# A change to a kernel

A Trainium2 kernel in raw Bass. Each change is traced through the code before it is run; then its result is given, and at the end why.

## The inputs

From the reference program:

~~~python
kernel_name = 'mk_hybrid_d2_jaxref_r8_0c78fb'
~~~

The reference program's inputs, by name, type and shape:

~~~text
L0_attn_a_x: float32 [4, 512, 128]
L0_attn_a_Wq: float32 [4, 128, 128]
L0_attn_a_Wk: float32 [4, 128, 128]
L0_attn_a_Wv: float32 [4, 128, 128]
L0_attn_a_Wo: float32 [4, 128, 128]
L0_attn_a_bo: float32 [4, 128]
L0_attn_a_ln1_g: float32 [4, 128]
L0_attn_a_ln1_b: float32 [4, 128]
L0_attn_a_W1: float32 [4, 128, 512]
L0_attn_a_b1: float32 [4, 512]
L0_attn_a_W2: float32 [4, 512, 128]
L0_attn_a_b2: float32 [4, 128]
L0_attn_a_ln2_g: float32 [4, 128]
L0_attn_a_ln2_b: float32 [4, 128]
L0_attn_b_w_attn: float32 [128, 384]
L0_attn_b_w_proj: float32 [128, 128]
L0_attn_b_embk: float32 [128, 8]
L0_attn_b_embv: float32 [128, 8]
L0_ffn_Wg: float32 [128, 8]
L0_ffn_bg: float32 [8]
L0_ffn_We: float32 [8, 128, 128]
L0_ffn_be: float32 [8, 128]
L1_attn_a_Wq: float32 [128, 128]
L1_attn_a_bq: float32 [128]
L1_attn_a_Wk: float32 [128, 128]
L1_attn_a_bk: float32 [128]
L1_attn_a_Wv: float32 [128, 128]
L1_attn_a_bv: float32 [128]
L1_attn_a_Wo: float32 [128, 128]
L1_attn_a_bo: float32 [128]
L1_attn_a_rel_k_emb: float32 [257, 8]
L1_attn_a_rel_v_emb: float32 [257, 8]
L1_attn_b_Wq: float32 [128, 128]
L1_attn_b_bq: float32 [128]
L1_attn_b_Wk: float32 [128, 128]
L1_attn_b_bk: float32 [128]
L1_attn_b_Wv: float32 [128, 128]
L1_attn_b_bv: float32 [128]
L1_attn_b_k_kernel: float32 [128, 256]
L1_attn_b_k_D: float32 [128]
L1_attn_b_ssm_kernel: float32 [128, 256]
L1_attn_b_D: float32 [128]
L1_attn_b_Wo: float32 [128, 128]
L1_attn_b_bo: float32 [128]
L1_ffn_wqkv: float32 [2, 128, 1536]
L1_ffn_q_scale: float32 [2, 64]
L1_ffn_k_scale: float32 [2, 64]
L1_ffn_wo: float32 [2, 512, 128]
L1_ffn_ln_g: float32 [2, 128]
L1_ffn_ln_b: float32 [2, 128]
L1_ffn_w1: float32 [2, 128, 682]
L1_ffn_b1: float32 [2, 682]
L1_ffn_w2: float32 [2, 341, 128]
L1_ffn_b2: float32 [2, 128]
~~~

## The kernel

This version passes the check below. Parts that the changes do not touch are left out, as marked.

~~~python
from contextlib import ExitStack
import concourse.bass as bass
from concourse import mybir
F32 = mybir.dt.float32
F32R = mybir.dt.float32r
ALU = mybir.AluOpType
ACT = mybir.ActivationFunctionType
AX = mybir.AxisListType
P = 128
C = 4
T = 512
NT = T // P
# ... lines 13 to 18 left out
HEADS_R, D_R, QG = 16, 8, 8
GROUPS = T // QG
TILES = C * GROUPS
CHUNKS = TILES // 4
BATCH = 16
BATCHES = TILES // BATCH
# ... lines 25 to 32 left out
DEPTH_W, HEADS_W, D_W, WIN = 2, 8, 64, 64
PAIRS = HEADS_W // 2
# ... lines 35 to 38 left out
    at, out = 0, {}
# ... lines 40 to 48 left out
WORK_W, LOW = 23328, 16168
# ... lines 50 to 54 left out
WW, WW_W = columns([
# ... lines 56 to 63 left out
    def __init__(self, kind, n, k, load, stream, norm, updated, shift, affine, rotations, weighed, c=0, w=0, i=0, half=0, which=0, conv=0,
                 x="", pt=0, hp=0, src="", via="", dst="", gain=None, table=None, name="", u=0, tile=None):
        self.kind, self.n, self.k = kind, n, k
        self.load, self.stream, self.norm, self.shift = load, stream, norm, shift
        self.updated = updated
        self.affine, self.rotations, self.weighed = affine, rotations, weighed
        self.c, self.w, self.i = c, w, i
        self.half, self.which, self.conv = half, which, conv
        self.x, self.pt, self.hp = x, pt, hp
        self.src, self.via, self.dst = src, via, dst
# ... lines 74 to 113 left out
def make_plan():
    plan, seen, released = [], {}, []
    banks, before, newest = [], [], [-1] * BANKS
    state = {"tile": 0, "stream": 0, "load": -1, "pool": range(BANKS)}
    lane_norm, lane_shift, lane_stream = [-1] * C, [-1] * C, [0] * C
    def add(kind, load=None, **more):
        n = seen.get(kind, 0)
        seen[kind] = n + 1
        lane = more.get("c", 0)
        if kind == "norm_mean":
            lane_norm[lane] += 1
        if kind == "shift":
            lane_shift[lane] += 1
        step = Step(kind, n, state["tile"], load=state["load"] if load is None else load, stream=state["stream"],
                    norm=lane_norm[lane], updated=tuple(lane_stream),
                    shift=lane_shift[lane], affine=seen.get("affine", 0),
                    rotations=seen.get("w_add", 0), weighed=seen.get("w_weigh", 0), **more)
        if kind == "norm_scale" and more["gain"]:
            seen["affine"] = seen.get("affine", 0) + 1
        if kind == "core":
            step.tile = tuple(newest)
        for name, a, b in LAST_READ.get(kind, ()):
            b_ = min(HELD if kind in ("a_values", "w_values") else state["pool"], key=lambda one: (newest[one], one))
            banks.append(b_)
            before.append(newest[b_])
            newest[b_] = len(released)
            released.append((name, state["stream"] + 1 if name == "stream_done" else a * n + b))
        state["tile"] += len(LAST_READ.get(kind, ()))
        if kind in ("enter", "a_out", "a_mlp_down", "expert_out", "r_out", "w_out", "w_mlp", "h_out", "fold"):
            state["stream"] += 1
            lane_stream[lane] = state["stream"]
        plan.append(step)
        return step
    def weights():
        state["load"] += 1
        add("weights", name=LOADS[state["load"]])
    def norm(**how):
# ... lines 151 to 154 left out
    def stage_a():
# ... lines 156 to 159 left out
        for layer in range(DEPTH_A):
# ... lines 161 to 163 left out
            for i in range(C * NT + 3):
                c, w = divmod(i, NT)
                if i == 0 and layer == 0:
# ... lines 167 to 169 left out
                if i == 0 and layer == 0:
# ... lines 171 to 179 left out
                if layer and i == 0:
                    add("norm_scale", c=2, **first)
                    add("norm_mean", c=3, **first)
                if layer and i == 1:
                    add("norm_scale", c=3, **first)
                if w == 3 and 1 <= c:
                    add("norm_mean", c=c - 1, **second)
                if w == 0 and 2 <= c:
                    add("norm_scale", c=c - 2, **second)
# ... lines 189 to 195 left out
                if i < C * NT:
                    add("a_weigh", c=c, w=w, i=i)
# ... lines 198 to 209 left out
            add("norm_scale", c=3, **second)
            down(0)
            down(1)
            if layer < DEPTH_A - 1:
                weights()
                if layer == 0:
                    add("tables", which=0)
                first["via"] = "stream"
                add("norm_mean", c=0, **first)
                third = up(2)
                add("norm_scale", c=0, **first)
# ... lines 221 to 227 left out
                add("norm_scale", c=1, **first)
# ... lines 229 to 236 left out
    def stage_e():
        weights()
        norm(src="outer", via="stream", dst="normed", gain=None, table=None)
        if seen.get("gate", 0) == 0:
            add("r_tables", which=0)
        add("gate")
        if seen["gate"] == 2:
            add("tables", which=1)
        for part in range(2 * C + 1):
# ... lines 246 to 250 left out
            if part == 2 * C - 1 and seen["gate"] == 2:
# ... lines 252 to 254 left out
    def stage_r(which):
        weights()
        norm(src="outer", via="stream", dst="normed", gain=None, table=None)
        for c in range(C):
            add("r_project", c=c, which=which)
        add("core", which=which)
        for c in range(C):
            add("r_out", c=c, which=which)
# ... lines 263 to 271 stand in the diff
            state["pool"] = SHORT
            items = [(c, x, pt) for c in range(C) for pt in range(PAIRS) for x in ("q", "k")]
            slot, newest_in = [], {}
            for r, (c, x, pt) in enumerate(items):
                slot.append(next(one for one in ((c - 1) % C, c) if not slot or one != slot[-1]))
            def rotate(r):
                c, x, pt = items[r]
                add("w_rotate", c=c, x=x, pt=pt, which=slot[r])
            def length(r):
                c, x, pt = items[r]
                add("w_length", c=c, x=x, pt=pt, which=slot[r], i=r - newest_in.get(slot[r], r - C))
                newest_in[slot[r]] = r
            def scale(r):
                c, x, pt = items[r]
                add("w_scale", c=c, x=x, pt=pt, which=slot[r])
            def added(r):
                c, x, pt = items[r]
                add("w_add", c=c, x=x, pt=pt, which=slot[r])
            lane_items, lane_pairs = 2 * PAIRS, PAIRS * NT // 2
            for j in range(lane_items + 3):
                if j >= 3:
                    scale(j - 3)
                if j < lane_items:
                    rotate(j)
# ... lines 296 to 301 stand in the diff
            pairs = [(c, i, hp) for c in range(C) for hp in range(PAIRS) for i in range(0, NT, 2)]
            first, held = seen.get("w_scores", 0), None
            for j in range(len(pairs) + 3):
                c, at = divmod(j, lane_pairs)
                r = lane_items + j
                if lane_items <= r - 1 < C * lane_items:
# ... lines 308 to 311 left out
                if r < C * lane_items:
# ... lines 313 to 321 left out
                        add("w_heads", c=lane, hp=hp, tile=held)
                if r < C * lane_items:
                    length(r)
                if lane_items <= r - 2 < C * lane_items:
                    scale(r - 2)
# ... lines 327 to 332 stand in the diff
                    lane, i, hp = pairs[j - 1]
                    add("w_turn", c=lane, i=i, hp=hp)
                if c and at == 2:
                    add("w_out", c=c - 1)
                if 0 < c < C and at == 2:
                    add("shift", c=c - 1, via="stream")
                if 0 < c < C and at == 4:
                    add("norm_mean", c=c - 1, **of_shifted)
# ... lines 341 to 346 stand in the diff
            add("w_mlp", c=1)
# ... lines 348 to 354 stand in the diff
                add("shift", c=2, via="stream")
                add("shift", c=3, via="stream")
            else:
                add("w_mlp", c=2)
                add("w_mlp", c=3)
        for c in range(C):
            add("fold", c=c)
    def stage_h():
        weights()
        add("h_kernels")
        norm(src="outer", via="stream", dst="normed", gain=None, table=None)
        for c in range(C):
            add("h_project", c=c)
        for conv in range(2):
            for c in range(C):
                add("h_turn", c=c, conv=conv)
                add("h_forward", c=c, conv=conv)
# ... lines 372 to 378 left out
    norm(src="outer", via="stream", dst="inner", gain=None, table=None)
# ... lines 380 to 384 left out
    norm(src="outer", via="stream", dst="inner", gain=None, table=None)
    stage_w()
    stage_h()
    norm(src="outer", via="stream", dst="inner", gain=None, table=None)
# ... lines 389 to 392 left out
class Tile:
    def __init__(self, which, G):
        self.which, self.G, self.g = which, G, G % BATCH
        self.at = which * TILES + G
# ... lines 397 to 401 left out
        self.cols = slice(QG * (G % QG), QG * (G % QG + 1))
# ... lines 403 to 405 left out
def hybrid_network(nc, ins, scratch, out):
    plan, released, bank_of, tile_before = make_plan()
    ctx = ExitStack()
    with ctx:
# ... lines 410 to 412 left out
        def sem(name):
            if name not in sems:
                sems[name] = ctx.enter_context(nc.semaphore(name))
            return sems[name]
        bank = [ctx.enter_context(nc.psum_tensor(f"bank{b}", [P, T], F32)) for b in range(BANKS)]
        tile_full = sem("tile_full")
# ... lines 419 to 423 left out
        shifted = sb("shifted", [P, C, T])
# ... lines 425 to 429 left out
        table_keys = sb("table_keys", [P, 4096], F32R)
        streams = {"outer": outer, "inner": inner, "normed": normed, "shifted": shifted}
        exact = sb("exact", [P, EXACT_W], F32R)
        with nc.sbuf_tensor("work", [P, WORK_W], F32) as work:
            pass
        low = sb("low", [P, LOW])
        halves = sb("halves", [P, WORK_W - LOW], F32R)
        cursor, place = [0], [work, WORK_W]
        def carve(*shape):
# ... lines 439 to 441 left out
            a = place[0][:, cursor[0]:cursor[0] + size]
            cursor[0] += size
            assert cursor[0] <= place[1], cursor[0]
# ... lines 445 to 459 left out
        cursor[0] = max(cursor[0], 8192)
        CN = carve(2, NB_A, LOC, 2, DH_A)
        QL = table_keys[:, :].rearrange("p (a h t) -> p a h t", a=2, h=LOC)
        place = [halves, WORK_W - LOW]
        cursor[0] = 0
        K_HI, K_LO = carve(2, T), carve(2, T)
        cursor[0] = 4096
        Q_HI, Q_BOTH = carve(2, T), carve(2, T)
        place = [work, WORK_W]
        HB = work[:, 0:8192].rearrange("p (a b c) -> p a b c", a=4, b=4)
        cursor[0] = 0
# ... lines 471 to 477 left out
        cursor[0] = 0
        place = [low, LOW]
# ... lines 480 to 486 left out
        cursor[0], place = 0, [halves, WORK_W - LOW]
# ... lines 488 to 490 left out
        place = [work, WORK_W]
        key_table = work[:, LOW + 2048:LOW + 2048 + ET_W]
        ET8 = work[0:D_R, LOW + 2048 + ET_W:LOW + 2048 + ET_W + 2 * T]
        value_table = table_low[:, 0:EV_W * D_R]
        far_before = table_low[:, EV_W * D_R:EV_W * D_R + 64]
        near_right = [shifted[:, 0:2, :].rearrange("p c t -> p (c t)")[:, 0:P * D_R],
                      shifted[:, 2:4, :].rearrange("p c t -> p (c t)")[:, 0:P * D_R], table_low[:, EV_W * D_R:(EV_W + P) * D_R]]
        at = WR_W + 2048 + T
        VT, VT_RIGHT, VT_LEFT = (slots[1][:, at + 32 * a:at + 32 * a + 32].rearrange("p (a d) -> p a d", d=D_R) for a in range(3))
        end_left, end_right = (slots[1][:, at + 96 + 8 * a:at + 104 + 8 * a] for a in range(2))
        KR_HI, KR_LO = (table_keys[:, a * C * T:(a + 1) * C * T].rearrange("p (c t) -> p c t", c=C) for a in range(2))
        PR = [PR3[:, 0], PR3[:, 1], PR3[:, 2], slots[1][:, WR_W + 2048:WR_W + 2048 + T]]
        WB = slots[1][:, WR_W:WR_W + 2 * HEADS_R * QG * QG].rearrange("p (a h q) -> p a h q", a=2, h=HEADS_R)
        cursor[0] = 0
        QW, KW = carve(PAIRS, T), carve(PAIRS, T)
        VW = carve(2, NT, T)
        R1, RS, R2 = carve(3, T), carve(3, T), carve(3, T)
        PW = carve(3, 4, 256)
# ... lines 509 to 514 stand in the diff
        RNW = squared
        rotary = table[:, 6144:8192].rearrange("p (a t) -> p a t", a=4)
        cursor[0] = 0
        QH, KH, VH = carve(C, T), carve(C, T), carve(C, T)
        KTH = carve(2, NT, P)
# ... lines 520 to 532 left out
        def wt(step, table_, name, lo=0, width=None):
            a, w = table_[name]
            s = slots[step.load % 2]
            return s[:, a + lo:a + lo + (w if width is None else width)]
# ... lines 537 to 541 left out
        def whole_words(ap):
            return ap.bitcast(F32)
# ... lines 544 to 546 left out
        def source_ready(eng, s, c):
            if s.via == "shift":
                eng.wait_ge(sem("shift_done"), C * s.shift + c + 1)
            elif s.via == "norm":
                eng.wait_ge(sem("norm_done"), C * (s.norm - (s.kind == "norm_mean")) + c + 1)
            else:
                eng.wait_ge(sem("stream_done"), s.updated[c])
        def reached(eng, name, count):
            if not isinstance(count, int) or count > 0:
                eng.wait_ge(sem(name), count)
# ... lines 557 to 564 left out
        def batch_after(T_, lag):
            k, rest = divmod(T_ - lag, BATCH)
            return k if rest == 0 and 0 <= k < BATCHES else None
        def folds_before(which, T_):
            return sum(lag + BATCH * k < T_ for lag in FOLDS[which] for k in range(BATCHES))
        def weights_here(eng, s):
            eng.wait_ge(sem(f"slot{s.load % 2}_loaded"), 16 * (s.load // 2 + 1))
        @block.sync
        def _(sp):
            stage_ends = {}
            for s in plan:
                if s.load >= 0 and s.kind not in ("weights", "tables"):
                    stage_ends[s.load] = s.stream + (s.kind in ("fold", "a_mlp_down", "expert_out", "r_out", "w_mlp", "h_out"))
            def tables(s):
                if s.which < 2:
                    w = s.which
                    if w == 1:
                        sp.wait_ge(sem("r_head_copied"), BATCHES)
                        sp.wait_ge(sem("r_key_halves"), 2)
# ... lines 584 to 586 left out
                    if w == 0:
                        sp.dma_start(ET8[0:D_R, first:first + rows], embk).then_inc(sem("embk_loaded"), 16)
                    else:
                        for at in (P - 1, SEG + QG - 1):
                            sp.dma_start(ET8[0:D_R, at:at + rows], embk).then_inc(sem("embk_loaded"), 16)
                    sp.dma_start(padded[0:first, :], bc(embv[0:1, :], [first, D_R])).then_inc(sem("embv_padded"), 16)
                    sp.dma_start(padded[first:first + rows, :], embv).then_inc(sem("embv_padded"), 16)
                    last = 2 * T - 1 - first - rows
                    sp.dma_start(padded[first + rows:2 * T - 1, :], bc(embv[rows - 1:rows, :], [last, D_R]))\
                        .then_inc(sem("embv_padded"), 16)
                    sp.wait_ge(sem("embv_padded"), 48 * (w + 1))
                    if w == 1:
                        sp.dma_start(VT, bass.AP(padded.tensor, EV_LO * D_R, [[4 * D_R, P], [D_R, 4], [1, D_R]])).then_inc(sem("embv_staged"), 16)
                        sp.dma_start(end_left, bass.AP(padded.tensor, 0, [[0, P], [1, D_R]])).then_inc(sem("embv_staged"), 16)
                        sp.dma_start(end_right, bass.AP(padded.tensor, (2 * T - 2) * D_R, [[0, P], [1, D_R]])).then_inc(sem("embv_staged"), 16)
                        relative = scratch[0]
                        sp.wait_ge(sem("embv_relative"), 2)
                        for at, rows_ in ((0, VT_LEFT), (T, VT_RIGHT)):
                            sp.dma_start(bass.AP(relative.tensor, at * D_R, [[4 * D_R, P], [D_R, 4], [1, D_R]]), rows_)\
                                .then_inc(sem("embv_relative_kept"), 16)
                        sp.wait_ge(sem("embk_near"), 1)
                    else:
                        sp.wait_ge(sem("embk_widened"), 3)
                    wide = ET_W if w == 0 else NEAR_W
                    for j in range(2 * QG):
                        shift = QG - 1 - j % QG
                        sp.dma_start(key_table[D_R * j:D_R * j + D_R, 0:wide], ET8[0:D_R, shift:shift + wide])\
                            .then_inc(sem("key_table"), 16)
                    if w == 0:
                        sp.dma_start(value_table, bass.AP(padded.tensor, EV_LO * D_R, [[D_R, P], [1, EV_W * D_R]]))\
                            .then_inc(sem("value_table"), 16)
                        sp.dma_start(far_before, bass.AP(padded.tensor, 0, [[0, P], [1, QG * D_R]]))\
                            .then_inc(sem("value_table"), 16)
                    else:
                        sp.wait_ge(sem("embv_relative_kept"), 32)
                        sp.dma_start(value_table, bass.AP(relative.tensor, 0, [[D_R, P], [1, EV_W * D_R]]))\
                            .then_inc(sem("value_table"), 16)
# ... lines 624 to 632 stand in the diff
                    sp.wait_ge(sem("stream_done"), stage_ends[s.load - 2])
                src = ins["w" + s.name]
                sp.dma_start(slots[s.load % 2][:, 0:src.shape[1]], src).then_inc(sem(f"slot{s.load % 2}_loaded"), 16)
            def w_rotate(s):
                sp.wait_ge(sem("w_sin"), s.n + 1)
                step = D_W // 2
                for a in range(0, P, step):
                    to = a ^ step
                    sp.dma_start(R2[to:to + step, s.n % 3, :], RS[a:a + step, s.n % 3, :]).then_inc(sem(f"w_swapped{s.n % 3}"), 16)
            def enter(s):
                x = ins["x"][s.c].rearrange("(a p) f -> p a f", p=P)
                sp.dma_start(token_io[:, s.c], x).then_inc(sem(f"x_loaded{s.c}"), 16)
            def leave(s):
                sp.wait_ge(sem("token_out_done"), s.n + 1)
                sp.dma_start(out[s.c].rearrange("(a p) f -> p a f", p=P), token_out[:, s.c])\
                    .then_inc(sem("out_written"), 16)
            sp.dma_start(const[:, :], ins["const"]).then_inc(sem("const_loaded"), 16)
            order = [s for s in plan if s.kind == "enter"] + [s for s in plan if s.kind == "weights"][:2]
            loads = {s.load: s for s in plan if s.kind == "weights"}
            for s in plan:
                if s.kind == "w_rotate" and s.load + 1 in loads and loads[s.load + 1] not in order:
                    order.append(loads[s.load + 1])
                if s.kind in ("weights", "tables", "leave", "w_rotate") and s not in order:
                    order.append(s)
            for s in order:
                {"tables": tables, "weights": weights, "enter": enter, "leave": leave, "w_rotate": w_rotate}[s.kind](s)
            sp.wait_ge(sem("out_written"), 16 * C)
        @block.tensor
        def _(pe):
            def take(k):
                if tile_before[k] >= 0:
                    name, count = released[tile_before[k]]
                    pe.wait_ge(sem(name), count)
                return tile_of(k)
            def mm(o, l, r, start=True, stop=True):
                return pe.matmul(o, l, r, start=start, stop=stop)
# ... lines 669 to 683 left out
            def norm_scale(s):
                pe.wait_ge(sem("norm_squared"), s.n + 1)
                mm(take(s.k)[:, :], k_("mean"), squared[:, s.c, :]).then_inc(tile_full, 1)
            def a_project(s):
                pe.wait_ge(sem("norm_done"), C * s.norm + s.c + 1)
# ... lines 689 to 691 left out
                for half in range(2):
                    o = take(s.k + 2 + half)
                    for a in range(2):
                        tt = 2 * half + a
                        last = mm(o[:, a * 256:(a + 1) * 256], y[:, tt * P:(tt + 1) * P], wt(s, WA, "qkv"))
# ... lines 697 to 761 left out
            def a_mlp(s):
                pe.wait_ge(sem("norm_done"), C * s.norm + s.c + 1)
# ... lines 764 to 771 left out
            def gate(s):
                o = take(s.k)
                for c in range(C):
                    pe.wait_ge(sem("norm_done"), C * s.norm + c + 1)
# ... lines 776 to 799 left out
            def r_project(s):
                pe.wait_ge(sem("norm_done"), C * s.norm + s.c + 1)
# ... lines 802 to 808 left out
            def core(s):
# ... lines 810 to 843 left out
                def scores(t):
                    Q, o = t.at // 4, bank[t.G % 2]
                    reached(pe, "r_exp", t.at - 1)
                    if t.block == 0 and t.g == 0:
                        pe.wait_ge(sem("r_keys_split"), C * s.which + t.lane + 1)
                    mine = slice((t.g % 4) * P, (t.g % 4 + 1) * P)
                    for half, keys_ in ((0, KR_HI), (0, KR_LO), (1, KR_HI)):
                        mm(o[:, 0:t.nk * P], A4[:, half, Q % 2, mine], keys_[:, t.lane, 0:t.nk * P],
# ... lines 852 to 854 left out
                    for half in range(2):
                        last = mm(o[:, lo:hi], B4[:, Q % 2, mine], two_tables[half][:, at_table:at_table + hi - lo],
# ... lines 857 to 861 left out
                def turn(t):
                    pe.wait_ge(sem("r_normal"), t.at + 1)
                    reached(pe, "r_turn_copied", t.at - 1)
# ... lines 865 to 868 left out
                def embedded(t):
                    pe.wait_ge(sem("r_turn_copied"), t.at + 1)
                    reached(pe, "r_chosen", t.at - 1)
# ... lines 872 to 876 left out
                    for j, b in enumerate(blocks):
# ... lines 878 to 880 left out
                        elif s.which and t.block < 2:
# ... lines 882 to 884 left out
                        for part in range(2):
                            to = 64 * (j % 2) + 32 * part
                            own = slice(QG // 2 * (1 - part), QG // 2 * (2 - part))
# ... lines 888 to 892 left out
                def values(T_):
                    k, part = divmod(T_ - VALUES, BATCH)
                    if not (0 <= k < BATCHES and part < QG):
# ... lines 896 to 901 left out
                    if part == 0:
                        pe.wait_ge(sem("r_values_spread"), 4 * (C * s.which + lane) + 4)
                        reached(pe, "r_head_copied", BATCHES * s.which + k)
# ... lines 905 to 910 left out
                def fold(T_):
                    for half, lag in enumerate(FOLDS[s.which]):
# ... lines 913 to 923 left out
                        else:
                            pe.wait_ge(sem("r_diagonal"), min(CHUNKS * 2, CHUNKS + (T_ - 4) // 4 + 1))
                            reached(pe, "r_position_copied", 4 * folds_before(s.which, T_))
# ... lines 927 to 941 left out
                    fold(T_)
                pe.wait_ge(sem("r_head_copied"), BATCHES * (s.which + 1))
                if s.which:
                    pe.wait_ge(sem("r_position_added"), 2 * BATCHES)
            def r_out(s):
# ... lines 947 to 959 stand in the diff
                for u in range(2):
                    i = s.i + u
                    lo = 0 if i else WIN
                    for a in range(2):
                        rows_ = slice(D_W * a, D_W * a + D_W)
# ... lines 965 to 989 left out
            def w_values(s):
                if s.hp == 0:
                    pe.wait_ge(sem("w_v_copied"), NT * (s.u // 8 + 1))
# ... lines 993 to 995 left out
            def w_out(s):
                pe.wait_ge(sem("w_heads_copied"), PAIRS * (s.n + 1))
                o = take(s.k)
                for pt in range(PAIRS):
                    last = mm(o[:, :], wt(s, WW, "o", pt * P, P), AW[:, pt, :], start=(pt == 0), stop=(pt == PAIRS - 1))
                last.then_inc(tile_full, 1)
            def w_mlp(s):
                pe.wait_ge(sem("norm_done"), C * s.norm + s.c + 1)
                for j in range(HT_W):
                    mm(take(s.k + 2 * j)[:, :], wt(s, WW, "w1g", j * P, P), normed[:, s.c, :]).then_inc(tile_full, 1)
                    mm(take(s.k + 2 * j + 1)[:, :], wt(s, WW, "w1a", j * P, P), normed[:, s.c, :]).then_inc(tile_full, 1)
                o = take(s.k + 2 * HT_W)
                for j in range(HT_W):
                    pe.wait_ge(sem("w_gated"), HT_W * s.n + j + 1)
                    last = mm(o[:, :], wt(s, WW, "w2", j * P, P), HW[:, s.n % 2, j, :], start=(j == 0), stop=(j == HT_W - 1))
# ... lines 1011 to 1027 left out
            def h_project(s):
                pe.wait_ge(sem("norm_done"), C * s.norm + s.c + 1)
                for j, x in enumerate("kvq"):
# ... lines 1031 to 1040 left out
            def h_forward(s):
# ... lines 1042 to 1060 left out
            parts = dict(weights=lambda s: weights_here(pe, s), enter=enter, leave=leave, norm_mean=norm_mean, norm_scale=norm_scale, a_project=a_project, a_context=a_context,
                         a_scores=a_scores, a_turn=a_turn, a_values=a_values, a_values_on=a_values_on, a_out=a_out, a_mlp=a_mlp, a_mlp_down=a_mlp_down, gate=gate, gate_turn=gate_turn,
# ... lines 1063 to 1071 left out
        def _(act):
# ... lines 1073 to 1080 left out
            def norm_scale(s):
# ... lines 1082 to 1085 left out
            def a_project(s):
# ... lines 1087 to 1092 left out
                for h in range(LOC):
                    r = slice(32 * h, 32 * h + 32)
                    copy(QL[r, b, h, :], whole_words(Q_BOTH[r, b, :])).then_inc(sem("a_local_copied"), 1)
# ... lines 1096 to 1123 left out
            def gate(s):
# ... lines 1125 to 1144 left out
            def core(s):
                def turned(t):
                    act.wait_ge(sem("r_turned"), t.at + 1)
                    m = t.G // QG
                    if t.G % QG == 0 and m >= 3:
                        act.wait_ge(sem("r_values"), BATCHES * s.which + (m - 3) // 2 + 1)
# ... lines 1151 to 1163 left out
            def w_rotate(s):
                if s.c == 0 and s.pt == 0 and s.x == "q":
                    act.wait_ge(sem("norm_done"), C * (s.norm + 1))
                full(s.k)
                act.activation(SQW[:, s.which, :], tile_of(s.k)[:, :], ACT.Square).then_inc(sem("w_squared"), 1)
            def w_length(s):
# ... lines 1170 to 1173 left out
                reached(act, "w_scaled", s.n - s.i + 1)
                act.activation(RNW[:, s.which, :], tile_of(s.k)[:, :], ACT.Exp, bias=eps_col[:, 2:3], scale=-0.5)\
                    .then_inc(sem("w_inverse"), 1)
            def w_value(s):
                copy(VW[:, s.c % 2, s.i, :], full(s.k)[:, :]).then_inc(sem("w_v_copied"), 1)
# ... lines 1179 to 1196 left out
            def w_mlp(s):
                for j in range(HT_W):
                    act.activation(GW[:, s.n % 2, j, :], full(s.k + 2 * j)[:, :], ACT.Gelu, bias=wt(s, WW, "b1g", j, 1))\
# ... lines 1200 to 1213 left out
            def h_forward(s):
                for part in range(2):
                    copy(XH[:, s.n % 2, part, :], full(s.k + part)[:, 0:DFT]).then_inc(sem("h_transformed"), 1)
            parts = dict(weights=lambda s: weights_here(act, s), norm_mean=norm_mean, norm_scale=norm_scale, a_project=a_project, a_context=a_context, a_scores=a_scores, a_turn=a_turn,
                         a_heads=a_heads, a_gelu=a_gelu, gate=gate, gate_turn=gate_turn, r_project=r_project, core=core, w_rotate=w_rotate,
                         w_length=w_length, w_value=w_value, w_exps=w_exps, w_turn=w_turn, w_heads=w_heads,
                         w_mlp=w_mlp, h_kernels=h_kernels, h_project=h_project, h_turn=h_turn, h_forward=h_forward)
            act.preload_act_table_set("natural_log_exp_and_others")
            act.wait_ge(sem("const_loaded"), 16)
            for s in plan:
                if s.kind in parts:
                    parts[s.kind](s)
        @block.vector
        def _(dve):
            chain = [0]
            def link(instruction):
                chain[0] += 1
                instruction.then_inc(sem("vector_chain"), 1)
                dve.wait_ge(sem("vector_chain"), chain[0])
            def full(k):
# ... lines 1234 to 1240 stand in the diff
                    dve.wait_ge(sem("embk_loaded"), 16)
                    dve.tensor_copy(ET8[:, 0:lo], bc(ET8[:, lo:lo + 1], [D_R, lo])).then_inc(sem("embk_widened"), 1)
                    dve.tensor_copy(ET8[:, hi:2 * T - 1], bc(ET8[:, hi - 1:hi], [D_R, 2 * T - 1 - hi]))\
                        .then_inc(sem("embk_widened"), 1)
                    dve.wait_ge(sem("embk_widened"), 2)
                    link(dve.tensor_tensor(ET8[:, lo:2 * T - 1], ET8[:, lo:2 * T - 1], bc(ET8[:, 0:1], [D_R, 2 * T - 1 - lo]), ALU.subtract))
# ... lines 1247 to 1250 left out
                dve.tensor_tensor(VT_LEFT, VT, bc(end_left.unsqueeze(1), row), ALU.subtract).then_inc(sem("embv_relative"), 1)
                dve.tensor_tensor(VT_RIGHT, VT, bc(end_right.unsqueeze(1), row), ALU.subtract).then_inc(sem("embv_relative"), 1)
                for a, end in enumerate((end_left, end_right)):
# ... lines 1254 to 1261 left out
                for lo, hi, one in ((0, right + rows, right + rows), (left, NEAR_W + QG - 1, SEG)):
                    link(dve.tensor_tensor(ET8[:, lo:hi], ET8[:, lo:hi], bc(ET8[:, one:one + 1], [D_R, hi - lo]), ALU.subtract))
# ... lines 1264 to 1281 left out
            def norm_mean(s):
                source_ready(dve, s, s.c)
                dve.tensor_tensor(centered[:, s.c, :], streams[s.src][:, s.c, :], full(s.k)[:, :], ALU.subtract)\
                    .then_inc(sem("norm_centered"), 1)
            def norm_scale(s):
# ... lines 1287 to 1293 left out
                    dve.tensor_tensor(dst, centered[:, s.c, :], squared[:, s.c, :], ALU.mult).then_inc(sem("norm_done"), 1)
# ... lines 1295 to 1298 left out
            def a_project(s):
                b = s.c % 2
                dve.wait_ge(sem("a_rounded"), 2 * s.n + 1)
                dve.scalar_tensor_tensor(out=Q_BOTH[:, b, :], in0=whole_words(Q_HI[:, b, :]), scalar=k_("low_rows"),
                                         in1=full(s.k)[:, :], op0=ALU.mult, op1=ALU.add).then_inc(sem("a_q_split"), 1)
                dve.wait_ge(sem("a_rounded"), 2 * s.n + 2)
                dve.tensor_tensor(K_LO[:, b, :], full(s.k + 1)[:, :], whole_words(K_HI[:, b, :]), ALU.subtract)\
# ... lines 1306 to 1314 left out
                dve.tensor_tensor(heads4(EB[:, :, 0:64]), heads4(q), per_head(qmax), ALU.subtract)
# ... lines 1316 to 1353 left out
            def a_weigh(s):
# ... lines 1355 to 1360 left out
            def gate(s):
# ... lines 1362 to 1367 left out
                dve.tensor_tensor(GL, GG, bc(gmax.unsqueeze(2), wide), ALU.subtract).then_inc(sem("gate_shifted"), 1)
# ... lines 1369 to 1401 left out
            def r_tables(s):
# ... lines 1403 to 1408 left out
                dve.tensor_tensor(EK_LO, key_table, whole_words(EK_HI), ALU.subtract).then_inc(sem("r_key_halves"), 1)
            def r_project(s):
                if s.which == 0:
                    whole = full(s.k)[:, :]
                else:
# ... lines 1414 to 1416 left out
                    whole = centered[:, s.c, :]
                link(dve.tensor_copy(QR_HI[:, s.c, :].bitcast(F32R), whole))
                dve.tensor_tensor(QR_LO[:, s.c, :], whole, QR_HI[:, s.c, :], ALU.subtract).then_inc(sem("r_q_copied"), 1)
                dve.wait_ge(sem("r_keys_copied"), C * s.which + s.c + 1)
                scalar, op = (float(D_R) ** -0.5, ALU.mult) if s.which == 0 else (wt(s, WR, "bk"), ALU.add)
                dve.scalar_tensor_tensor(out=KR_LO[:, s.c, :], in0=tile_of(s.k + 1)[:, :], scalar=scalar,
                                         in1=whole_words(KR_HI[:, s.c, :]), op0=op, op1=ALU.subtract).then_inc(sem("r_keys_split"), 1)
            def core(s):
# ... lines 1425 to 1450 left out
                def position_copy(T_):
                    for half, lag in enumerate(FOLDS[s.which]):
# ... lines 1453 to 1455 left out
                        dve.wait_ge(sem("r_folded"), 2 * BATCHES + folds_before(s.which, T_))
# ... lines 1457 to 1470 left out
                def head_copy(T_):
# ... lines 1472 to 1474 left out
                    dve.wait_ge(sem("r_values"), BATCHES * s.which + k + 1)
# ... lines 1476 to 1485 left out
                    last.then_inc(sem("r_head_copied"), 1)
# ... lines 1487 to 1498 left out
            def w_rotate(s):
# ... lines 1500 to 1502 left out
                reached(dve, "w_scaled", s.n - 2)
                dve.wait_ge(sem("w_squared"), s.n + 1)
                dve.scalar_tensor_tensor(out=R1[:, s.n % 3, :], in0=full(s.k)[:, :], scalar=wt(s, WW, s.x + "s"),
                                         in1=rotary[:, t, :], op0=ALU.mult, op1=ALU.mult).then_inc(sem("w_cos"), 1)
                dve.scalar_tensor_tensor(out=RS[:, s.n % 3, :], in0=full(s.k)[:, :], scalar=wt(s, WW, s.x + "s"),
                                         in1=rotary[:, t + 1, :], op0=ALU.mult, op1=ALU.mult).then_inc(sem("w_sin"), 1)
            def w_scale(s):
                dve.wait_ge(sem("w_added"), s.n + 1)
                dve.wait_ge(sem("w_inverse"), s.n + 1)
                dve.scalar_tensor_tensor(out=(QW if s.x == "q" else KW)[:, s.pt, :], in0=RNW[:, s.which, :], scalar=1e12,
# ... lines 1513 to 1527 left out
            def w_weigh(s):
# ... lines 1529 to 1532 left out
            def w_mlp(s):
                for j in range(HT_W):
                    o = full(s.k + 2 * j + 1)[:, :]
                    dve.wait_ge(sem("w_gelu"), HT_W * s.n + j + 1)
                    dve.scalar_tensor_tensor(out=HW[:, s.n % 2, j, :], in0=o, scalar=wt(s, WW, "b1a", j, 1),
                                             in1=GW[:, s.n % 2, j, :], op0=ALU.add, op1=ALU.mult).then_inc(sem("w_gated"), 1)
                add_residual(s, s.k + 2 * HT_W, inner, wt(s, WW, "b2"))
            def h_forward(s):
# ... lines 1541 to 1557 left out
            parts = dict(weights=lambda s: weights_here(dve, s), tables=tables, r_tables=r_tables, enter=enter, leave=leave, norm_mean=norm_mean, norm_scale=norm_scale, fold=fold, a_project=a_project,
                         a_linear=a_linear, a_context=a_context, a_scores=a_scores, a_turn=a_turn, a_weigh=a_weigh,
                         a_out=a_out, a_mlp_down=a_mlp_down, gate=gate, expert=expert, expert_out=expert_out, r_project=r_project,
                         core=core, r_out=r_out, w_rotate=w_rotate, w_scale=w_scale, w_scores=w_scores, w_turn=w_turn,
                         w_weigh=w_weigh, w_out=w_out, w_mlp=w_mlp, h_forward=h_forward, h_inverse=h_inverse, h_out=h_out)
            dve.wait_ge(sem("const_loaded"), 16)
            for s in plan:
                if s.kind in parts:
                    parts[s.kind](s)
        @block.gpsimd
        def _(pool):
            half = P // 2
            def norm_scale(s):
                if s.gain:
                    if s.affine == 0:
                        pool.memset(whole_words(QL), 0.0).then_inc(sem("a_q_cleared"), 1)
# ... lines 1574 to 1576 left out
                    pool.tensor_scalar(a, a, wt(s, s.table, s.gain[1]), None, ALU.add).then_inc(sem("norm_done"), 1)
                    pool.wait_ge(sem("norm_done"), C * s.norm + s.c + 1)
            def shift(s):
                reached(pool, "w_added", s.rotations)
                reached(pool, "w_weighed", s.weighed)
                source_ready(pool, s, s.c)
                if s.n == 0:
                    pool.memset(shifted[half:P, :, 0:1], 0.0).then_inc(sem("first_cleared"), 1)
                    pool.wait_ge(sem("first_cleared"), 1)
                if s.c == 0 and s.via == "norm":
                    for lane in range(C):
                        source_ready(pool, s, lane)
                    stage = s.n // (2 * DEPTH_W * C)
                    pool.memset(PW.rearrange("p a b t -> p (a b) t")[:, :, 0:P], 0.0).then_inc(sem("pad_cleared"), 1)
                    pool.wait_ge(sem("pad_cleared"), stage + 1)
# ... lines 1592 to 1597 stand in the diff
                    rows_ = value_table.rearrange("p (x d) -> p x d", d=D_R)
                    pool.tensor_tensor(rows_, rows_, bc(far_before[:, 0:D_R].unsqueeze(1), [P, EV_W, D_R]), ALU.subtract)\
                        .then_inc(sem("value_table_relative"), 1)
            def core(s):
                pool.wait_ge(sem("stream_done"), s.stream)
                pool.memset(VS, 0.0).then_inc(sem("r_values_cleared"), 1)
                pool.wait_ge(sem("r_values_cleared"), s.which + 1)
                def spread(t):
# ... lines 1606 to 1617 left out
                    elif s.which:
# ... lines 1619 to 1626 left out
                def lane_values(T_):
# ... lines 1628 to 1630 left out
                    elif rest or not 1 <= lane < C:
                        return
                    pool.wait_ge(sem("r_values_copied"), C * s.which + lane + 1)
                    if lane:
                        pool.wait_ge(sem("r_values"), BATCHES * s.which + NT * lane)
# ... lines 1636 to 1649 left out
            def a_weigh(s):
# ... lines 1651 to 1655 left out
            def w_weigh(s):
# ... lines 1657 to 1659 left out
            def w_add(s):
                pool.wait_ge(sem("w_cos"), s.n + 1)
                pool.wait_ge(sem(f"w_swapped{s.n % 3}"), 64 * (s.n // 3 + 1))
                pool.tensor_tensor(R1[:, s.n % 3, :], R1[:, s.n % 3, :], R2[:, s.n % 3, :], ALU.add).then_inc(sem("w_added"), 1)
            def h_forward(s):
                b = s.n % 2
# ... lines 1666 to 1672 stand in the diff
                    parts[s.kind](s)
def shape_constants():
    import numpy as np
    p = np.arange(P)
    const = np.zeros((P, CONST_W), np.float32)
    def put(name, a):
        at, w = CONST[name]
# ... lines 1680 to 1721 left out
def lay_out(inputs):
    import numpy as np
    arrays = {}
    def pack(name, names, width, parts):
        a = np.zeros((P, width), np.float32)
        for key, value in parts.items():
# ... lines 1728 to 1739 left out
    for i in range(DEPTH_A):
# ... lines 1741 to 1743 left out
        linear = slice(LOC * DH_A, P)
        pack(f"wA{i}", WA, WA_W, {
            "q_loc": twice_each(A["Wq"][i]), "k_loc": twice_each(A["Wk"][i]),
            "qkv": np.concatenate([A["Wq"][i][:, linear], A["Wk"][i][:, linear], A["Wv"][i]], 1),
# ... lines 1748 to 1750 left out
    pack("wE", WE, WE_W, {"experts": inputs["L0_ffn_We"].transpose(2, 0, 1), "gate": inputs["L0_ffn_Wg"],
# ... lines 1752 to 1759 left out
    for i in range(DEPTH_W):
        q, k, v = (W["wqkv"][i][:, j * inner:(j + 1) * inner] for j in range(3))
        twice = lambda a: column(np.concatenate([a, a]))
        pack(f"wW{i}", WW, WW_W, {
# ... lines 1764 to 1794 left out
~~~

## The check

Each version is built for the chip and then run in the instruction-level simulator with its race detector on. The run must end, and the outputs must be finite and agree with the reference within bounds. A version can fail by a data race, a semaphore race, a deadlock, NaN or inf, wrong values, a read of memory that it has not written, or a refusal by the build. The simulator fills memory that was never written with NaN and refuses most reads of bytes that still belong to an earlier tile.

## Change 1, to the kernel above

~~~diff
--- before.py
+++ after.py
@@ -263,9 +263,12 @@
     def stage_w():
         of_shifted = dict(src="shifted", via="shift", dst="normed", gain=("g", "b"), table=WW)
         weights()
+        add("w_halves")
         if seen.get("shift", 0) == 0:
             add("tables", which=2)
-        for c in range(C):
+        add("shift", c=0, via="norm")
+        add("w_split", c=0)
+        for c in range(1, C):
             add("shift", c=c, via="norm")
         for layer in range(DEPTH_W):
             load = state["load"]
@@ -296,6 +299,8 @@
                     added(j)
                 if 1 <= j <= lane_items:
                     length(j - 1)
+                if j == lane_items // 2:
+                    add("w_split", c=1)
                 if j == lane_items:
                     for a in range(NT):
                         add("w_value", c=0, i=a)
@@ -327,6 +332,8 @@
                 if j < len(pairs):
                     lane, i, hp = pairs[j]
                     add("w_weigh", c=lane, i=i, hp=hp)
+                if at == 3 and c + 2 < C:
+                    add("w_split", c=c + 2)
                 if c + 1 < C and at in (3, 4, 5, 6):
                     add("w_value", c=c + 1, i=at - 3)
                 if 1 <= j <= len(pairs):
@@ -341,6 +348,8 @@
                 if 0 < c < C and at == 6:
                     add("norm_scale", c=c - 1, **of_shifted)
             state["pool"] = range(BANKS)
+            if seen["tables"] == 3 and layer == DEPTH_W - 1:
+                add("tables", which=3)
             add("shift", c=3, via="stream")
             add("w_mlp", c=0)
             add("norm_mean", c=3, **of_shifted)
@@ -348,7 +357,9 @@
             add("norm_scale", c=3, **of_shifted)
             if layer < DEPTH_W - 1:
                 weights()
+                add("w_halves")
                 add("shift", c=0, via="stream")
+                add("w_split", c=0)
                 add("w_mlp", c=2, load=load)
                 add("shift", c=1, via="stream")
                 add("w_mlp", c=3, load=load)
@@ -509,6 +520,10 @@
         TW = carve(2, 2, T)
         AW = carve(PAIRS, T)
         small_w = carve(4, 12)
+        tail = WORK_W - LOW - 6 * T
+        assert cursor[0] <= LOW + tail
+        W_HI, W_LO = (halves[:, tail + a * 3 * T:tail + (a + 1) * 3 * T].rearrange("p (x f) -> p x f", x=3) for a in range(2))
+        XS = table_keys[:, 0:4 * T].rearrange("p (l a t) -> p l a t", l=2, a=2)
         HW = work[:, PAIRS * T:PAIRS * T + 2 * HT_W * T].rearrange("p (a b c) -> p a b c", a=2, b=HT_W)
         GW = work[:, PAIRS * T + 2 * HT_W * T:PAIRS * T + 4 * HT_W * T].rearrange("p (a b c) -> p a b c", a=2, b=HT_W)
         SQW = centered
@@ -624,9 +639,12 @@
                         for a in range(3):
                             sp.dma_start(near_right[a], bass.AP(relative.tensor, (T + P * a) * D_R, [[D_R, P], [1, P * D_R]]))\
                                 .then_inc(sem("value_table"), 16)
-                else:
+                elif s.which == 2:
                     sp.wait_ge(sem("r_head_copied"), 2 * BATCHES)
                     sp.dma_start(table[:, 6144:8192], ins["rotary"]).then_inc(sem("rotary_loaded"), 16)
+                else:
+                    sp.wait_ge(sem("w_v_copied"), NT * C * DEPTH_W)
+                    sp.wait_ge(sem("w_squared"), 2 * PAIRS * C * DEPTH_W)
                     sp.dma_start(table[:, 0:6144], ins["dft"]).then_inc(sem("dft_loaded"), 16)
             def weights(s):
                 if s.load >= 2:
@@ -947,13 +965,25 @@
                 o = take(s.k)[:, :]
                 mm(o, wt(s, WR, "o"), centered[:, s.c, :]).then_inc(tile_full, 1)
             def w_rotate(s):
-                pe.wait_ge(sem("shift_done"), C * s.shift + s.c + 1)
-                mm(take(s.k)[:, :], wt(s, WW, s.x, s.pt * P, P), shifted[:, s.c, :]).then_inc(tile_full, 1)
+                layer = s.n // (2 * PAIRS * C)
+                x = "qkv".index(s.x)
+                pe.wait_ge(sem("w_split"), 2 * (C * layer + s.c + 1))
+                pe.wait_ge(sem("w_halved"), 6 * layer + 2 * x + 2)
+                o, mine = take(s.k)[:, :], slice(s.pt * P, s.pt * P + P)
+                mm(o, W_HI[:, x, mine], XS[:, s.c % 2, 0, :], stop=False)
+                mm(o, W_HI[:, x, mine], XS[:, s.c % 2, 1, :], start=False, stop=False)
+                mm(o, W_LO[:, x, mine], XS[:, s.c % 2, 0, :], start=False).then_inc(tile_full, 1)
             def w_length(s):
                 pe.wait_ge(sem("w_squared"), s.n + 1)
                 mm(take(s.k)[:, :], k_("pair_ones"), SQW[:, s.which, :]).then_inc(tile_full, 1)
             def w_value(s):
-                mm(take(s.k)[:, :], shifted[:, s.c, s.i * P:(s.i + 1) * P], wt(s, WW, "v")).then_inc(tile_full, 1)
+                layer = s.n // (NT * C)
+                pe.wait_ge(sem("w_split"), 2 * (C * layer + s.c + 1))
+                pe.wait_ge(sem("w_halved"), 6 * layer + 6)
+                o, mine = take(s.k)[:, :], slice(s.i * P, s.i * P + P)
+                mm(o, XS[:, s.c % 2, 0, mine], W_HI[:, 2, :], stop=False)
+                mm(o, XS[:, s.c % 2, 0, mine], W_LO[:, 2, :], start=False, stop=False)
+                mm(o, XS[:, s.c % 2, 1, mine], W_HI[:, 2, :], start=False).then_inc(tile_full, 1)
             def w_scores(s):
                 pe.wait_ge(sem("w_scaled"), 8 * (s.n // 8) + 2 * s.hp + 2)
                 banks = [take(s.k + a) for a in range(2)]
@@ -1234,7 +1264,7 @@
                 dve.wait_ge(tile_full, k + 1)
                 return tile_of(k)
             def tables(s):
-                if s.which == 2:
+                if s.which >= 2:
                     return
                 if s.which == 0:
                     lo, hi = T - P, T
@@ -1592,6 +1622,28 @@
                 pool.tensor_copy(shifted[0:half, s.c, :], inner[0:half, s.c, :])
                 pool.tensor_copy(shifted[half:P, s.c, 1:T], inner[half:P, s.c, 0:T - 1]).then_inc(sem("shift_done"), 1)
                 pool.wait_ge(sem("shift_done"), s.n + 1)
+            def w_halves(s):
+                layer = s.n
+                if layer == 0:
+                    pool.wait_ge(sem("r_head_copied"), 2 * BATCHES)
+                else:
+                    pool.wait_ge(sem("w_v_copied"), NT * C * layer)
+                reached(pool, "w_added", s.rotations)
+                for x, name in enumerate("qkv"):
+                    whole = wt(s, WW, name)
+                    pool.tensor_copy(W_HI[:, x, :], whole).then_inc(sem("w_halved"), 1)
+                    pool.wait_ge(sem("w_halved"), 6 * layer + 2 * x + 1)
+                    pool.tensor_tensor(W_LO[:, x, :], whole, whole_words(W_HI[:, x, :]), ALU.subtract).then_inc(sem("w_halved"), 1)
+                pool.wait_ge(sem("w_halved"), 6 * layer + 6)
+            def w_split(s):
+                reached(pool, "w_v_copied", NT * (s.n - 1 if s.c > 1 else s.n - s.c))
+                reached(pool, "w_added", s.rotations)
+                pool.wait_ge(sem("shift_done"), C * s.shift + s.c + 1)
+                pool.tensor_copy(XS[:, s.c % 2, 0, :], shifted[:, s.c, :]).then_inc(sem("w_split"), 1)
+                pool.wait_ge(sem("w_split"), 2 * s.n + 1)
+                pool.tensor_tensor(XS[:, s.c % 2, 1, :], shifted[:, s.c, :], whole_words(XS[:, s.c % 2, 0, :]), ALU.subtract)\
+                    .then_inc(sem("w_split"), 1)
+                pool.wait_ge(sem("w_split"), 2 * s.n + 2)
             def gate(s):
                 if s.n == 0:
                     pool.wait_ge(sem("value_table"), 32)
@@ -1666,7 +1718,7 @@
                 pool.wait_ge(sem("h_multiplied"), s.n + 1)
                 pool.tensor_tensor(YH[:, b, 0, :], M1[:, b, 0, :], M2[:, b, 1, :], ALU.subtract).then_inc(sem("h_product"), 1)
                 pool.tensor_tensor(YH[:, b, 1, :], M1[:, b, 1, :], M2[:, b, 0, :], ALU.add).then_inc(sem("h_product"), 1)
-            parts = dict(weights=lambda s: weights_here(pool, s), norm_scale=norm_scale, shift=shift, gate=gate, core=core, a_weigh=a_weigh, w_weigh=w_weigh, w_add=w_add, h_forward=h_forward)
+            parts = dict(weights=lambda s: weights_here(pool, s), norm_scale=norm_scale, shift=shift, w_halves=w_halves, w_split=w_split, gate=gate, core=core, a_weigh=a_weigh, w_weigh=w_weigh, w_add=w_add, h_forward=h_forward)
             pool.wait_ge(sem("const_loaded"), 16)
             for s in plan:
                 if s.kind in parts:
~~~

### Trace

1. Hunks in order.
   - `stage_w` head: adds `w_halves`, and `w_split` c=0 after the first shift.
   - First loop: `w_split` c=1 at j=4.
   - Second loop: `w_split` c+2 at `at == 3`.
   - Tail: `tables` which=3 in the last layer; layer 1's `w_halves` and `w_split` c=0.
   - Buffers: `W_HI`, `W_LO` in `halves`; `XS` in `table_keys`.
   - Sync: the dft load moves from which=2 to which=3, behind two waits.
   - PE: `w_rotate` and `w_value` become three matmuls each.
   - Vector: `tables` returns for which>=2.
   - Pool: `w_halves`, `w_split`, semaphores `w_halved`, `w_split`, and the `parts` entries.

2. Space. The carve in stage W is QW 2048, KW 2048, VW 4096, R1/RS/R2 4608, PW 3072, TW 2048, AW 2048, small_w 48, a total of 20016 words. `tail = 7160 - 3072 = 4088`, so the assert compares 20016 with 16168 + 4088 = 20256 and holds. `W_HI` is halves 4088 to 5624 and `W_LO` is 5624 to 7160, the exact end. These are work words 20256 to 23328, above every carved W buffer. No new SBUF is allocated.

3. Does R still use those words when `w_halves` writes them? The pool waits only `r_head_copied` at 2*BATCHES. `key_table` starts at 18216 and ET8 lies ET_W further with 1024 words, inside `halves`; both serve table building long before the last head copy. The carves of lines 488 to 490 are left out. `two_tables` is read by `scores`, which precedes the values that head copies need. No printed access reaches words 20256 and up at that time. This closes on the printed lines only.

4. Operand legality. `wt(s, WW, "q")` is used with offsets pt*P for four pairs, so its width is 512, matching `W_HI[:, x, :]`. All pool operands are in SBUF, which GpSimd can access; the Trainium skill forbids it PSUM only. Matmul operands are F32R on both sides and are written by instructions whose output is F32R, as `QR_HI` is on Vector. Outputs are [128,512] fp32, one bank. `W_LO` reads `whole_words(W_HI)` after `w_halved` 6*layer+2x+1, so the same-engine read is fenced.

5. `w_halved` counts. Layer 0: q gives 1, 2; k gives 3, 4; v gives 5, 6. PE waits 2x+2: q 2, k 4, v 6 in `w_value`. Layer 1 adds 6. Only the pool increments. Could the wait for 3 be met before `W_LO` of q is done? Even so, that wait guards only the k copy, and the skill describes GpSimd's queue as strict FIFO. Two successive increments stay ordered.

6. Overwriting `W_HI` in layer 1. The pool waits `w_v_copied` 16, so all v matmuls are done, and `w_added` 32. Each `w_add` follows `w_cos`, which follows the rotate tile. All 32 layer-0 rotations have therefore read `W_HI`. Closed.

7. `w_split` numbering. lane_items = 8 and lane_pairs = 8. The order is c=0 before the loop, c=1 at j=4, c=2 at second-loop j=3, c=3 at j=11 (c=1, at=3); at j=19, c+2=4 is skipped. Layer 1 gives n=4..7. PE waits 2*(C*layer+c+1), equal to 2n+2, which the pool reaches.

8. Reuse of `XS` slots. For n=2, c=2 the wait is NT*1 = 4, lane 0's values copied. For n=3 it is 8, lanes 0 and 1. For n=4, c=0 it is 16; for n=5, c=1 it is 16; for n=6 it is 20. Rotations: at j=3 lane 0's eight items lie behind earlier `w_add` steps, since each is scaled by the end of the first loop and `w_scale` needs `w_added`. At j=11 items through at least 15 have been added. Both readers of each slot are covered.

9. Is the value of `shifted` right? Each split waits C*s.shift+c+1. Layer 0: 1, 2, 3, 4. The reshift of lane 0 comes at j=10, after its split; lane 3's reshift comes after the loop, after j=11. In layer 1 the lane shift index is 2, giving waits 9 to 12, while the shift of c=3 via stream is the eighth and shift 0 the ninth. The pool holds each split until complete, so a later shift cannot overwrite a read in flight.

10. Deadlock. Pool's split c=2 at j=3 waits for values of lane 0, placed at j == 8 of the first loop, so ACT and PE reach them first. Lane 1 values at j=3..6 need split c=1, already issued. Lane 2 rotations begin at r=16, j=8, after split c=2. Lane 3 values start at j=19, after j=11. Layer 1's `w_halves` waits on the second W load, which sync issues before the first layer-0 `w_rotate`. No cycle appears.

11. dft. The condition sees three `tables` steps, which 0, 1, 2, so which=3 is added once in the last layer. The wait `w_v_copied` = 4*4*2 = 32 and `w_squared` = 2*4*4*2 = 64 are exactly the totals. Both are increments by ACT after PE tiles, hence all reads of `XS` are finished before table 0:6144 is overwritten, whether or not it aliases `table_keys`. Rotary stays at 6144:8192 and keeps its earlier load. Readers of dft wait in left-out lines, under the unchanged `dft_loaded` count 16.

12. Slot reuse. `w_halves` reads the weight slot; a later load waits `stage_ends`, overwritten last by `w_mlp` c=3 with load=load, which depends through rotations on the halves. H buffers may cover `W_HI`, but PE runs all its W reads before H matmuls in program order, and `matmul` completion is in order per the skill, so evacuations follow. Accumulation is also sound: each tile starts once, then continues with start=False, in one bank group, hi*hi plus both cross terms.

13. Weighing: every new reader has a producer wait with matching counts, and every reuse a covering wait. The riskiest access is the first `W_HI` write over the R region, closed by the `r_head_copied` wait on what is printed; left-out carves keep some doubt. The forecast is a pass.

Verdict before the run: it passes the check (chance of passing: 78 in 100).

### Result

The version passed the check. It also gave the right result on a Trainium2 chip.

## Why change 1 passed

A near version failed with a data race:

~~~text
RaceCondition: Serialization hazard (Pool instruction with Q7 core 4 writing SBUF partitions 64-79 then Pool instruction with Q7 core 0 writing SBUF partitions 64-79): the earlier instruction is Pool instruction #528 and engine Pool is only synchronized with Pool instructions through #527 when the current instruction issues; two Q7 cores both reading, or both writing, the same 16 SBUF partitions at the same time can corrupt data and hang the Pool engine (seen on trn2 hardware). Make the Pool engine wait for the earlier instruction's completion before it issues the current one.
Earlier instruction:
[cut]
~~~

From that version to this one:

~~~diff
--- before.py
+++ after.py
@@ -1265,5 +1265,5 @@
                 return tile_of(k)
             def tables(s):
-                if s.which == 2:
+                if s.which >= 2:
                     return
                 if s.which == 0:
@@ -1635,4 +1635,5 @@
                     pool.wait_ge(sem("w_halved"), 6 * layer + 2 * x + 1)
                     pool.tensor_tensor(W_LO[:, x, :], whole, whole_words(W_HI[:, x, :]), ALU.subtract).then_inc(sem("w_halved"), 1)
+                pool.wait_ge(sem("w_halved"), 6 * layer + 6)
             def w_split(s):
                 reached(pool, "w_v_copied", NT * (s.n - 1 if s.c > 1 else s.n - s.c))
@@ -1643,4 +1644,5 @@
                 pool.tensor_tensor(XS[:, s.c % 2, 1, :], shifted[:, s.c, :], whole_words(XS[:, s.c % 2, 0, :]), ALU.subtract)\
                     .then_inc(sem("w_split"), 1)
+                pool.wait_ge(sem("w_split"), 2 * s.n + 2)
             def gate(s):
                 if s.n == 0:
~~~

The easiest place to break is the end of a new Pool step. `w_halves` and `w_split` write operands starting at partition 0, so core 4 serves partitions 64-79. The next step is often a `shift`, whose `shifted[half:P, ...]` operands start at partition 64, so core 0 serves partitions 64-79. The waits at the head of `shift` (`w_added`, `w_weighed`, `norm_done` or `stream_done`) do not cover a Pool subtraction directly before it.

Two added lines order them: `pool.wait_ge(sem("w_halved"), 6 * layer + 6)` and `pool.wait_ge(sem("w_split"), 2 * s.n + 2)`. The near version lacks both. Its message names core 4 then core 0 on partitions 64-79, synchronized only through #527. That fits a subtraction left unawaited after the awaited copy before it. The pair is likely `w_halves`' last `W_LO` subtraction and the first shift's `memset` of `shifted[half:P, :, 0:1]`; the message as printed names no buffers.

The rule comes from the message, with the Trainium skill's GPSIMD page agreeing that consecutive Pool instructions are no barrier between cores. `shift` already ends with its own wait, `pool.wait_ge(sem("shift_done"), s.n + 1)`. The near version's `s.which == 2` test, under which `tables` 3 would not return early on Vector, also differs. What it alone would do is not run, and this message does not concern it.

The trace in hindsight. The forecast was right. Recounted: 20016 words against 20256, `w_halved` 6 per layer, `w_split` waits of 2n+2, 32 rotations in layer 0, and 32 and 64 for the dft waits all agree with the code. No step decided the real risk. Step 9 used the closing wait of `w_split` ("The pool holds each split until complete"), but only to keep a later shift from overwriting `shifted` during a read. No step set the closing waits of `w_halves` and `w_split` against the Q7 cores of the following `shift`, and step 5 treated Pool ordering only inside `w_halves`. Step 13 instead named the first `W_HI` write as riskiest. Steps 3, 8 and 11 rested partly on left-out lines: the carves, the `w_add` placement and the dft readers. The passing run leaves no fault reported there.

To carry over. When a change adds a Pool step on operands starting at partition 0 beside Pool steps on operands starting at partition 64, check that its last instruction is awaited before the next one issues, since different cores serve the same partitions.
